# A change to a kernel

A Trainium2 kernel in Tile. Each change is traced through the code before it is run; then its result is given, and at the end why.

## The reference

~~~python
import numpy as np
import jax
import jax.numpy as jnp
def _softmax(x, axis=-1):
    return jax.nn.softmax(x, axis=axis)
def _gelu(x):
    return jax.nn.gelu(x, approximate=True)
def _silu(x):
    return jax.nn.silu(x)
def _sigmoid(x):
    return jax.nn.sigmoid(x)
def _layernorm(x, axis=-1, eps=1e-05):
    m = jnp.mean(x, axis=axis, keepdims=True)
    v = jnp.var(x, axis=axis, keepdims=True)
    return (x - m) / jnp.sqrt(v + eps)
def _scatter_add(tgt, idx, src, axis=0):
    return tgt.at[idx].add(src)
def _segment_sum(src, seg, n):
    return jax.ops.segment_sum(src, seg, n)
kernel_name = 'mk_flamingo_gated_d1_seqx_r8_c08aa6'
def setup_inputs(seed: int=0):
    np.random.seed(seed)
    _w = jnp.asarray
    def _rec_inputs():
        import jax
        import jax.numpy as jnp
        _rk = jax.random.key(seed)
        x = -0.000125 + 0.9999 * jax.random.normal(jax.random.fold_in(_rk, 1), (128, 64, 128), jnp.float32)
        _lenS = 64 - jax.random.randint(jax.random.fold_in(_rk, 7), (128,), 0, max(1, 64 // 4) + 1, jnp.int32)
        _lenS2 = 64 - jax.random.randint(jax.random.fold_in(_rk, 8), (128,), 0, max(1, 64 // 4) + 1, jnp.int32)
        _ctx_1024P = jax.random.normal(jax.random.fold_in(_rk, 11), (128, 16, 128), jnp.float32)
        _ctx_1024c = jax.random.dirichlet(jax.random.fold_in(_rk, 511), 0.3 * jnp.ones((16,), jnp.float32), (128, 64))
        _ctx_1024t = jnp.einsum('bsk,bkd->bsd', _ctx_1024c, _ctx_1024P)
        _ctx_1024t = _ctx_1024t * jax.lax.rsqrt(jnp.mean(jnp.square(_ctx_1024t)) + 1e-12) * 0.953939
        ctx_1024 = -1.52775e-05 + 0.999936 * (_ctx_1024t + 0.3 * jax.random.normal(jax.random.fold_in(_rk, 611), (128, 64, 128), jnp.float32))
        _g = jax.random.normal(jax.random.fold_in(_rk, 9001), (2, 1), jnp.float32)
        _g = jnp.sign(_g) * jnp.maximum(jnp.abs(_g), 1.0) + (_g == 0) * 1.0
        g_xattn = _g[0]
        g_ffn = _g[1]
        return (x, ctx_1024, g_xattn, g_ffn)
    x, ctx_1024, g_xattn, g_ffn = _rec_inputs()
    def _L0_xattn_setup():
        import jax, jax.numpy as jnp
        import numpy as np
        import math
        NHEADS = 16
        CAUSAL = True
        NEG_INF = -1e+18
        key = jax.random.key(seed)
        kq, kk, kv = jax.random.split(key, 3)
        B, S, D = (4, 1024, 128)
        q = jax.random.normal(kq, (B, S, D), dtype=jnp.float32)
        k = jax.random.normal(kk, (B, S, D), dtype=jnp.float32)
        v = jax.random.normal(kv, (B, S, D), dtype=jnp.float32)
        return {'q': q, 'k': k, 'v': v}
    _L0_xattn_all = _L0_xattn_setup()
    _L0_xattn_in = {k: v for k, v in _L0_xattn_all.items() if k in ()}
    del _L0_xattn_all
    def _L0_ffn_setup():
        import jax, jax.numpy as jnp
        import numpy as np
        D, H, E, K, S = (128, 256, 8, 2, 1)
        B, L = (4, 256)
        key = jax.random.key(seed)
        ks = jax.random.split(key, 9)
        std = 0.02
        return {'x': jax.random.normal(ks[0], (B, L, D), dtype=jnp.float32), 'router_w': jax.random.normal(ks[1], (E, D), dtype=jnp.float32) * std, 'experts_bias': jnp.zeros((E,), dtype=jnp.float32), 'w1': jax.random.normal(ks[2], (E, D, H), dtype=jnp.float32) * std, 'w3': jax.random.normal(ks[3], (E, D, H), dtype=jnp.float32) * std, 'w2': jax.random.normal(ks[4], (E, H, D), dtype=jnp.float32) * std, 'sw1': jax.random.normal(ks[5], (S, D, H), dtype=jnp.float32) * std, 'sw3': jax.random.normal(ks[6], (S, D, H), dtype=jnp.float32) * std, 'sw2': jax.random.normal(ks[7], (S, H, D), dtype=jnp.float32) * std}
    _L0_ffn_all = _L0_ffn_setup()
    _L0_ffn_in = {k: v for k, v in _L0_ffn_all.items() if k in ('router_w', 'experts_bias', 'w1', 'w3', 'w2', 'sw1', 'sw3', 'sw2')}
    del _L0_ffn_all
    return {'x': x, 'ctx_1024': ctx_1024, 'g_xattn': g_xattn, 'g_ffn': g_ffn, 'L0_ffn_router_w': _L0_ffn_in['router_w'], 'L0_ffn_experts_bias': _L0_ffn_in['experts_bias'], 'L0_ffn_w1': _L0_ffn_in['w1'], 'L0_ffn_w3': _L0_ffn_in['w3'], 'L0_ffn_w2': _L0_ffn_in['w2'], 'L0_ffn_sw1': _L0_ffn_in['sw1'], 'L0_ffn_sw3': _L0_ffn_in['sw3'], 'L0_ffn_sw2': _L0_ffn_in['sw2']}
def reference(x, ctx_1024, g_xattn, g_ffn, L0_ffn_router_w, L0_ffn_experts_bias, L0_ffn_w1, L0_ffn_w3, L0_ffn_w2, L0_ffn_sw1, L0_ffn_sw3, L0_ffn_sw2):
    import jax
    import jax.numpy as jnp
    def _L0_xattn_ref(q, k, v):
        import jax, jax.numpy as jnp
        import numpy as np
        import math
        NHEADS = 16
        CAUSAL = True
        NEG_INF = -1e+18
        B, S, D = q.shape
        hd = D // NHEADS
        qh = q.reshape(B, S, NHEADS, hd)
        kh = k.reshape(B, S, NHEADS, hd)
        vh = v.reshape(B, S, NHEADS, hd)
        scores = jnp.einsum('bsqd,bskd->bsqk', qh, kh) / math.sqrt(hd)
        if CAUSAL:
            mask = jnp.tril(jnp.ones((NHEADS, NHEADS), dtype=bool))
            scores = jnp.where(mask, scores, jnp.asarray(NEG_INF, scores.dtype))
        attn = jax.nn.softmax(scores, axis=-1)
        out = jnp.einsum('bsqk,bskd->bsqd', attn, vh)
        return out.reshape(B, S, D)
    def _L0_ffn_ref(x, router_w, experts_bias, w1, w3, w2, sw1, sw3, sw2):
        import jax, jax.numpy as jnp
        import numpy as np
        D, H, E, K, S = (128, 256, 8, 2, 1)
        B, L = (4, 256)
        b, l, d = x.shape
        xf = x.reshape(-1, d)
        sg = jnp.einsum('td,sdh->tsh', xf, sw1)
        su = jnp.einsum('td,sdh->tsh', xf, sw3)
        shared_out = jnp.einsum('tsh,shd->td', jax.nn.silu(sg) * su, sw2)
        logits = xf @ router_w.T + experts_bias
        rw, sel = jax.lax.top_k(logits, K)
        rw = jax.nn.softmax(rw.astype(jnp.float32), axis=-1).astype(x.dtype)
        cw = (jax.nn.one_hot(sel, E, dtype=x.dtype) * rw[..., None]).sum(axis=1)
        g = jnp.einsum('td,edh->teh', xf, w1)
        u = jnp.einsum('td,edh->teh', xf, w3)
        eo = jax.nn.silu(g) * u
        moe_out = jnp.einsum('te,teh,ehd->td', cw, eo, w2)
        return (moe_out + shared_out).reshape(b, l, d)
    x = x + jnp.tanh(g_xattn[0]) * _L0_xattn_ref(_layernorm(x, axis=-1), ctx_1024, ctx_1024)
    x = x + jnp.tanh(g_ffn[0]) * _L0_ffn_ref(_layernorm(x, axis=-1), L0_ffn_router_w, L0_ffn_experts_bias, L0_ffn_w1, L0_ffn_w3, L0_ffn_w2, L0_ffn_sw1, L0_ffn_sw3, L0_ffn_sw2)
    return x
_drawn_inputs = setup_inputs
def setup_inputs(seed=0):
    import zlib
    import numpy as np
    out = dict(_drawn_inputs(seed))
    spreads = {'L0_ffn_experts_bias': (0.0, 0.8)}
    factors = {'L0_ffn_router_w': 8.0,
     'L0_ffn_w1': 8.0,
     'L0_ffn_w3': 8.0,
     'L0_ffn_w2': 8.0,
     'L0_ffn_sw1': 8.0,
     'L0_ffn_sw3': 8.0,
     'L0_ffn_sw2': 8.0}
    for name, (base, spread) in spreads.items():
        noise = np.random.default_rng([zlib.crc32(name.encode()), seed]).standard_normal(out[name].shape)
        drawn = base * np.exp(spread * noise) if base else spread * noise
        out[name] = jnp.asarray(drawn.astype(out[name].dtype))
    for name, factor in factors.items():
        out[name] = (out[name] * factor).astype(out[name].dtype)
    return out
~~~

## The kernel

This version passes the check below.

~~~python
import math
from contextlib import ExitStack
import concourse.bass as bass
import concourse.tile as tile
from concourse import mybir
from concourse.masks import make_identity
from concourse._compat import with_exitstack
FP = mybir.dt.float32
AF = mybir.ActivationFunctionType
ALU = mybir.AluOpType
AX = mybir.AxisListType
PSUM = bass.MemoryType.PSUM
P = 128
D = 128
H = 256
E = 8
NH = 16
HD = D // NH
J = 4
G = P * J
QB = 4
NB = NH // QB
NKS = [QB * (b + 1) for b in range(NB)]
OFFS = [sum(QB * n for n in NKS[:b]) for b in range(NB)]
NS = sum(QB * n for n in NKS)
EPS = 1e-5
NEG_INF = -1e18
LOWEST = -3e38
@with_exitstack
def kernel_body(
    ctx: ExitStack,
    tc: tile.TileContext,
    x: bass.AP,
    ctx_in: bass.AP,
    g_xattn: bass.AP,
    g_ffn: bass.AP,
    router_w: bass.AP,
    experts_bias: bass.AP,
    w1: bass.AP,
    w3: bass.AP,
    w2: bass.AP,
    sw1: bass.AP,
    sw3: bass.AP,
    sw2: bass.AP,
    out: bass.AP,
):
    nc = tc.nc
    B, L, _ = x.shape
    NG = B * L // G
    xg = x.rearrange("b l d -> (b l) d").rearrange("(g p j) d -> g p j d", p=P, j=J)
    cg = ctx_in.rearrange("b l d -> (b l) d").rearrange("(g p j) d -> g p j d", p=P, j=J)
    og = out.rearrange("b l d -> (b l) d").rearrange("(g p j) d -> g p j d", p=P, j=J)
    const = ctx.enter_context(tc.tile_pool(name="const", bufs=1))
    io = ctx.enter_context(tc.tile_pool(name="io", bufs=3))
    att = ctx.enter_context(tc.tile_pool(name="att", bufs=2))
    big = ctx.enter_context(tc.tile_pool(name="big", bufs=2))
    small = ctx.enter_context(tc.tile_pool(name="small", bufs=3))
    ffn = ctx.enter_context(tc.tile_pool(name="ffn", bufs=3))
    ps_up = ctx.enter_context(tc.tile_pool(name="ps_up", bufs=2, space=PSUM))
    ps_dn = ctx.enter_context(tc.tile_pool(name="ps_dn", bufs=2, space=PSUM))
    ps_m = ctx.enter_context(tc.tile_pool(name="ps_m", bufs=2, space=PSUM))
    loaded = {}
    def load(g):
        xt = io.tile([P, J, D], FP, tag="xt", name=f"xt_{g}")
        ct = io.tile([P, J, D], FP, tag="ct", name=f"ct_{g}")
        nc.sync.dma_start(out=xt, in_=xg[g])
        nc.sync.dma_start(out=ct, in_=cg[g])
        loaded[g] = (xt, ct)
    load(0)
    rw = const.tile([E, D], FP, name="rw")
    nc.scalar.dma_start(out=rw, in_=router_w)
    gx = const.tile([P, 1], FP, name="gx")
    nc.scalar.dma_start(out=gx, in_=g_xattn.partition_broadcast(P))
    gf = const.tile([P, 1], FP, name="gf")
    nc.scalar.dma_start(out=gf, in_=g_ffn.partition_broadcast(P))
    eb = const.tile([P, E], FP, name="eb")
    nc.scalar.dma_start(out=eb, in_=experts_bias.partition_broadcast(P))
    w1s = const.tile([P, E + 1, H], FP, name="w1s")
    w3s = const.tile([P, E + 1, H], FP, name="w3s")
    w2s = const.tile([P, E + 1, H // P, D], FP, name="w2s")
    nc.scalar.dma_start(out=w1s[:, E, :], in_=sw1[0])
    nc.scalar.dma_start(out=w3s[:, E, :], in_=sw3[0])
    nc.scalar.dma_start(out=w2s[:, E], in_=sw2[0].rearrange("(c p) d -> p c d", p=P))
    for lo in range(0, E, 4):
        hi = lo + 4
        nc.scalar.dma_start(out=w1s[:, lo:hi, :], in_=w1[lo:hi].rearrange("e d h -> d e h"))
        nc.scalar.dma_start(out=w3s[:, lo:hi, :], in_=w3[lo:hi].rearrange("e d h -> d e h"))
        for e in range(lo, hi):
            nc.sync.dma_start(out=w2s[:, e], in_=w2[e].rearrange("(c p) d -> p c d", p=P))
    ident = const.tile([P, P], FP, name="ident")
    make_identity(nc, ident)
    mhalf = const.tile([P, J], FP, name="mhalf")
    nc.gpsimd.memset(mhalf, -0.5)
    rank = const.tile([P, E], FP, name="rank")
    for e in range(E):
        nc.gpsimd.memset(rank[:, e : e + 1], float(E - e))
    later = const.tile([P, QB, QB], FP, name="later")
    later_f = later.rearrange("p q k -> p (q k)")
    nc.gpsimd.memset(later_f, 0.0)
    nc.gpsimd.affine_select(
        out=later_f,
        in_=later_f,
        pattern=[[1, QB], [-1, QB]],
        compare_op=ALU.is_ge,
        fill=NEG_INF,
        base=0,
        channel_multiplier=0,
    )
    later_b = later.unsqueeze(1).to_broadcast([P, J, QB, QB])
    tgx = const.tile([P, 1], FP, name="tgx")
    nc.scalar.activation(tgx, gx, AF.Tanh)
    tgf = const.tile([P, 1], FP, name="tgf")
    nc.scalar.activation(tgf, gf, AF.Tanh)
    rwT = const.tile([P, E], FP, name="rwT")
    rwp = ps_m.tile([P, E], FP, tag="psm", name="rwp")
    nc.tensor.transpose(rwp, rw, ident[:E, :E])
    nc.vector.tensor_copy(rwT, rwp)
    rank_b = rank.unsqueeze(1).to_broadcast([P, J, E])
    eb_b = eb.unsqueeze(1).to_broadcast([P, J, E])
    def layernorm(dst, src, g, which):
        st = small.tile([P, J, 6], FP, tag=f"st{which}", name=f"st{which}_{g}")
        mv = small.tile([P, J, 2], FP, tag=f"mv{which}", name=f"mv{which}_{g}")
        for j in range(J):
            nc.vector.bn_stats(st[:, j, :], src[:, j, :])
        for j in range(J):
            nc.vector.bn_aggr(mv[:, j, :], st[:, j, :])
        ve = small.tile([P, J], FP, tag=f"ve{which}", name=f"ve{which}_{g}")
        nc.vector.tensor_scalar(ve, mv[:, :, 1], EPS, None, ALU.add)
        rs = small.tile([P, J], FP, tag=f"rs{which}", name=f"rs{which}_{g}")
        nc.gpsimd.tensor_tensor(rs, ve, mhalf, ALU.pow)
        for j in range(J):
            nc.vector.tensor_scalar(
                dst[:, j, :], src[:, j, :], mv[:, j, 0:1], rs[:, j : j + 1],
                ALU.subtract, ALU.mult,
            )
    ready = {}
    def prepare(g):
        xt, ct = loaded.pop(g)
        if g + 1 < NG:
            load(g + 1)
        q = att.tile([P, J, D], FP, tag="q", name=f"q_{g}")
        layernorm(q, xt, g, "a")
        vT = att.tile([P, J, HD, NH], FP, tag="vT", name=f"vT_{g}")
        nc.scalar.copy(vT, ct.rearrange("p j (k d) -> p j d k", d=HD))
        yield
        pr = big.tile([P, J, NS * HD], FP, tag="pr", name=f"pr_{g}")
        for j in range(J):
            for b, nk in enumerate(NKS):
                nc.vector.tensor_tensor(
                    pr[:, j, OFFS[b] * HD : (OFFS[b] + QB * nk) * HD].rearrange(
                        "p (q k d) -> p q k d", q=QB, d=HD
                    ),
                    q[:, j, b * QB * HD : (b + 1) * QB * HD]
                    .rearrange("p (q d) -> p q d", d=HD)
                    .unsqueeze(2)
                    .to_broadcast([P, QB, nk, HD]),
                    ct[:, j, : nk * HD]
                    .rearrange("p (k d) -> p k d", d=HD)
                    .unsqueeze(1)
                    .to_broadcast([P, QB, nk, HD]),
                    ALU.mult,
                )
            yield
        s = att.tile([P, J, NS], FP, tag="s", name=f"s_{g}")
        nc.vector.tensor_reduce(
            s.rearrange("p j n -> p (j n)"),
            pr.rearrange("p j (n d) -> p (j n) d", d=HD),
            AX.X,
            ALU.add,
        )
        yield
        def rows(t, b):
            return t[:, :, OFFS[b] : OFFS[b] + QB * NKS[b]].rearrange(
                "p j (q k) -> p j q k", q=QB
            )
        for b, nk in enumerate(NKS):
            diag = rows(s, b)[:, :, :, nk - QB : nk]
            nc.gpsimd.tensor_tensor(diag, diag, later_b, ALU.add)
        mx = small.tile([P, J, NH], FP, tag="mx", name=f"mx_{g}")
        for b, nk in enumerate(NKS):
            nc.vector.tensor_reduce(mx[:, :, b * QB : (b + 1) * QB], rows(s, b), AX.X, ALU.max)
        for b, nk in enumerate(NKS):
            nc.vector.tensor_tensor(
                rows(s, b),
                rows(s, b),
                mx[:, :, b * QB : (b + 1) * QB].unsqueeze(3).to_broadcast([P, J, QB, nk]),
                ALU.subtract,
            )
        pe = att.tile([P, J, NS], FP, tag="pe", name=f"pe_{g}")
        nc.scalar.activation(pe, s, AF.Exp, scale=1.0 / math.sqrt(HD))
        yield
        den = small.tile([P, J, NH], FP, tag="den", name=f"den_{g}")
        for b, nk in enumerate(NKS):
            nc.vector.tensor_reduce(den[:, :, b * QB : (b + 1) * QB], rows(pe, b), AX.X, ALU.add)
        rd = small.tile([P, J, NH], FP, tag="rd", name=f"rd_{g}")
        nc.vector.reciprocal(rd, den)
        nc.vector.tensor_scalar(rd, rd, tgx, None, ALU.mult)
        o = att.tile([P, J, D], FP, tag="o", name=f"o_{g}")
        pv = big.tile([P, J * NS * HD], FP, tag="pr", name=f"pv_{g}")
        for b, nk in enumerate(NKS):
            n = QB * HD * nk
            base = J * OFFS[b] * HD
            for j in range(J):
                nc.vector.tensor_tensor(
                    pv[:, base + j * n : base + (j + 1) * n].rearrange(
                        "p (q d k) -> p q d k", q=QB, d=HD
                    ),
                    pe[:, j, OFFS[b] : OFFS[b] + QB * nk]
                    .rearrange("p (q k) -> p q k", q=QB)
                    .unsqueeze(2)
                    .to_broadcast([P, QB, HD, nk]),
                    vT[:, j, :, :nk].unsqueeze(1).to_broadcast([P, QB, HD, nk]),
                    ALU.mult,
                )
            nc.vector.tensor_reduce(
                o[:, :, b * QB * HD : (b + 1) * QB * HD],
                pv[:, base : base + J * n].rearrange("p (j m k) -> p j m k", j=J, k=nk),
                AX.X,
                ALU.add,
            )
            yield
        o16 = o.rearrange("p j (h d) -> p (j h) d", d=HD)
        nc.vector.tensor_tensor(
            o16,
            o16,
            rd.rearrange("p j h -> p (j h)").unsqueeze(2).to_broadcast([P, J * NH, HD]),
            ALU.mult,
        )
        x1 = io.tile([P, J, D], FP, tag="x1", name=f"x1_{g}")
        nc.gpsimd.tensor_tensor(x1, o, xt, ALU.add)
        yield
        xn = att.tile([P, J, D], FP, tag="xn", name=f"xn_{g}")
        layernorm(xn, x1, g, "b")
        tp = ps_m.tile([P, J, P], FP, tag="psm", name=f"tp_{g}")
        for j in range(J):
            nc.tensor.transpose(tp[:, j, :], xn[:, j, :], ident)
        xT = att.tile([P, J, P], FP, tag="xT", name=f"xT_{g}")
        nc.scalar.copy(xT, tp)
        yield
        lp = ps_m.tile([P, J, E], FP, tag="psm", name=f"lp_{g}")
        for j in range(J):
            nc.tensor.matmul(lp[:, j, :], xT[:, j, :], rwT, start=True, stop=True)
        def r8(name):
            return small.tile([P, J, E], FP, tag=name, name=f"{name}_{g}")
        def r1(name):
            return small.tile([P, J], FP, tag=name, name=f"{name}_{g}")
        def wide(t):
            return t.unsqueeze(2).to_broadcast([P, J, E])
        lg = r8("lg")
        nc.vector.tensor_tensor(lg, lp, eb_b, ALU.add)
        def best(src, n):
            m, eq, r, sel = r1(f"m{n}"), r8(f"eq{n}"), r1(f"r{n}"), r8(f"sel{n}")
            nc.vector.tensor_reduce(m, src, AX.X, ALU.max)
            nc.vector.tensor_tensor(eq, src, wide(m), ALU.is_equal)
            nc.vector.tensor_tensor(eq, eq, rank_b, ALU.mult)
            nc.vector.tensor_reduce(r, eq, AX.X, ALU.max)
            nc.vector.tensor_tensor(sel, wide(r), rank_b, ALU.is_equal)
            return m, sel
        m1, sel1 = best(lg, 1)
        lg2 = r8("lg2")
        nc.vector.scalar_tensor_tensor(lg2, sel1, LOWEST, lg, ALU.mult, ALU.add)
        m2, sel2 = best(lg2, 2)
        df, ex, w_1, w_2 = r1("df"), r1("ex"), r1("w_1"), r1("w_2")
        nc.vector.tensor_tensor(df, m2, m1, ALU.subtract)
        nc.scalar.activation(ex, df, AF.Exp)
        nc.vector.tensor_scalar(w_1, ex, 1.0, None, ALU.add)
        nc.vector.reciprocal(w_1, w_1)
        nc.vector.tensor_scalar(w_1, w_1, tgf, None, ALU.mult)
        nc.vector.tensor_tensor(w_2, w_1, ex, ALU.mult)
        cw = r8("cw")
        nc.vector.tensor_tensor(sel1, sel1, wide(w_1), ALU.mult)
        nc.vector.tensor_tensor(sel2, sel2, wide(w_2), ALU.mult)
        nc.vector.tensor_tensor(cw, sel1, sel2, ALU.add)
        ready[g] = (x1, xT, cw)
        yield
    def up(g, e):
        x1, xT, cw = ready[g]
        rhs = xT.rearrange("p j t -> p (j t)")
        h = ffn.tile([P, H // P, G], FP, tag="h", name=f"h_{g}_{e}")
        for c in range(H // P):
            gp = ps_up.tile([P, G], FP, tag="gp", name=f"gp_{g}_{e}_{c}")
            nc.tensor.matmul(gp, w1s[:, e, c * P : (c + 1) * P], rhs, start=True, stop=True)
            upp = ps_up.tile([P, G], FP, tag="upp", name=f"up_{g}_{e}_{c}")
            nc.tensor.matmul(upp, w3s[:, e, c * P : (c + 1) * P], rhs, start=True, stop=True)
            sg = ffn.tile([P, G], FP, tag="sg", name=f"sg_{g}_{e}_{c}")
            nc.scalar.activation(sg, gp, AF.Silu)
            nc.vector.tensor_tensor(h[:, c, :], sg, upp, ALU.mult)
        return h
    acc = {}
    def down(g, e, h):
        x1, xT, cw = ready[g]
        op = ps_dn.tile([P, J, D], FP, tag="op", name=f"op_{g}_{e}")
        for j in range(J):
            for c in range(H // P):
                nc.tensor.matmul(
                    op[:, j, :],
                    h[:, c, j * P : (j + 1) * P],
                    w2s[:, e, c, :],
                    start=(c == 0),
                    stop=(c == H // P - 1),
                )
        if e == E:
            acc[g] = io.tile([P, J, D], FP, tag="acc", name=f"acc_{g}")
            nc.vector.scalar_tensor_tensor(acc[g], op, tgf, x1, ALU.mult, ALU.add)
            return
        for j in range(J):
            nc.vector.scalar_tensor_tensor(
                acc[g][:, j, :], op[:, j, :], cw[:, j, e : e + 1], acc[g][:, j, :],
                ALU.mult, ALU.add,
            )
        if e == E - 1:
            nc.sync.dma_start(out=og[g], in_=acc.pop(g))
    order = [E, *range(E)]
    for _ in prepare(0):
        pass
    pending = None
    for g in range(NG):
        parts = prepare(g + 1) if g + 1 < NG else iter(())
        for e in order:
            h = up(g, e)
            if pending is not None:
                down(*pending)
            pending = (g, e, h)
            for _ in range(2):
                next(parts, None)
        for _ in parts:
            pass
    down(*pending)
_INS = [
    "x", "ctx_1024", "g_xattn", "g_ffn", "L0_ffn_router_w", "L0_ffn_experts_bias",
    "L0_ffn_w1", "L0_ffn_w3", "L0_ffn_w2", "L0_ffn_sw1", "L0_ffn_sw3", "L0_ffn_sw2",
]
_OUTS = [((128, 64, 128), "float32")]
def kernel(**inputs):
    import numpy as _np
    import concourse.bacc as _bacc
    import concourse.tile as _tile
    from concourse import mybir as _mybir
    from concourse.bass_utils import run_bass_kernel_spmd as _run
    nc = _bacc.Bacc("TRN2", target_bir_lowering=False, num_devices=1)
    arrays, args = {}, []
    for name in _INS:
        a = _np.ascontiguousarray(inputs[name])
        arrays[f"in_{name}_dram"] = a
        args.append(
            nc.dram_tensor(
                f"in_{name}_dram", a.shape, _mybir.dt.from_np(a.dtype), kind="ExternalInput"
            ).ap()
        )
    for i, (shape, dtype) in enumerate(_OUTS):
        dt = _mybir.dt.from_np(_np.dtype(dtype))
        args.append(nc.dram_tensor(f"out_{i}_dram", shape, dt, kind="ExternalOutput").ap())
    with _tile.TileContext(nc) as tc:
        kernel_body(tc, *args)
    r = _run(nc, [arrays], core_ids=[0])
    got = tuple(r.results[0][f"out_{i}_dram"] for i in range(len(_OUTS)))
    return got[0]
~~~

## The check

Each version is built for the chip and then run in the instruction-level simulator with its race detector on. The run must end, and the outputs must be finite and agree with the reference within bounds. A version can fail by a data race, a semaphore race, a deadlock, NaN or inf, wrong values, a read of memory that it has not written, or a refusal by the build. The simulator fills memory that was never written with NaN and refuses most reads of bytes that still belong to an earlier tile. Tile gives a tile its slot at its first write; tiles of one tag take their slots in the order in which the code first writes them, while other ready work may be reordered; a deadlock over slots is found when the kernel is built.

## Change 1, to the kernel above

~~~diff
--- before.py
+++ after.py
@@ -6,18 +6,22 @@
 from concourse.masks import make_identity
 from concourse._compat import with_exitstack
 FP = mybir.dt.float32
+I32 = mybir.dt.int32
 AF = mybir.ActivationFunctionType
 ALU = mybir.AluOpType
 AX = mybir.AxisListType
 PSUM = bass.MemoryType.PSUM
+DRAM = bass.MemoryType.DRAM
 P = 128
 D = 128
 H = 256
 E = 8
+K = 2
 NH = 16
 HD = D // NH
 J = 4
 G = P * J
+KJ = K * J
 QB = 4
 NB = NH // QB
 NKS = [QB * (b + 1) for b in range(NB)]
@@ -26,6 +30,8 @@
 EPS = 1e-5
 NEG_INF = -1e18
 LOWEST = -3e38
+STAGES = [5, 4, 4, 3]
+WW = 2 * H + (H // P) * D
 @with_exitstack
 def kernel_body(
     ctx: ExitStack,
@@ -47,15 +53,19 @@
     nc = tc.nc
     B, L, _ = x.shape
     NG = B * L // G
+    assert sum(STAGES) == NG
     xg = x.rearrange("b l d -> (b l) d").rearrange("(g p j) d -> g p j d", p=P, j=J)
     cg = ctx_in.rearrange("b l d -> (b l) d").rearrange("(g p j) d -> g p j d", p=P, j=J)
     og = out.rearrange("b l d -> (b l) d").rearrange("(g p j) d -> g p j d", p=P, j=J)
     const = ctx.enter_context(tc.tile_pool(name="const", bufs=1))
+    dram = ctx.enter_context(tc.tile_pool(name="dram", bufs=1, space=DRAM))
     io = ctx.enter_context(tc.tile_pool(name="io", bufs=3))
     att = ctx.enter_context(tc.tile_pool(name="att", bufs=2))
     big = ctx.enter_context(tc.tile_pool(name="big", bufs=2))
     small = ctx.enter_context(tc.tile_pool(name="small", bufs=3))
-    ffn = ctx.enter_context(tc.tile_pool(name="ffn", bufs=3))
+    ffn = ctx.enter_context(tc.tile_pool(name="ffn", bufs=2))
+    wts = ctx.enter_context(tc.tile_pool(name="wts", bufs=3))
+    plans = ctx.enter_context(tc.tile_pool(name="plans", bufs=1))
     ps_up = ctx.enter_context(tc.tile_pool(name="ps_up", bufs=2, space=PSUM))
     ps_dn = ctx.enter_context(tc.tile_pool(name="ps_dn", bufs=2, space=PSUM))
     ps_m = ctx.enter_context(tc.tile_pool(name="ps_m", bufs=2, space=PSUM))
@@ -75,22 +85,31 @@
     nc.scalar.dma_start(out=gf, in_=g_ffn.partition_broadcast(P))
     eb = const.tile([P, E], FP, name="eb")
     nc.scalar.dma_start(out=eb, in_=experts_bias.partition_broadcast(P))
-    w1s = const.tile([P, E + 1, H], FP, name="w1s")
-    w3s = const.tile([P, E + 1, H], FP, name="w3s")
-    w2s = const.tile([P, E + 1, H // P, D], FP, name="w2s")
-    nc.scalar.dma_start(out=w1s[:, E, :], in_=sw1[0])
-    nc.scalar.dma_start(out=w3s[:, E, :], in_=sw3[0])
-    nc.scalar.dma_start(out=w2s[:, E], in_=sw2[0].rearrange("(c p) d -> p c d", p=P))
-    for lo in range(0, E, 4):
-        hi = lo + 4
-        nc.scalar.dma_start(out=w1s[:, lo:hi, :], in_=w1[lo:hi].rearrange("e d h -> d e h"))
-        nc.scalar.dma_start(out=w3s[:, lo:hi, :], in_=w3[lo:hi].rearrange("e d h -> d e h"))
-        for e in range(lo, hi):
-            nc.sync.dma_start(out=w2s[:, e], in_=w2[e].rearrange("(c p) d -> p c d", p=P))
+    w1s = const.tile([P, H], FP, name="w1s")
+    w3s = const.tile([P, H], FP, name="w3s")
+    w2s = const.tile([P, H // P, D], FP, name="w2s")
+    nc.scalar.dma_start(out=w1s, in_=sw1[0])
+    nc.scalar.dma_start(out=w3s, in_=sw3[0])
+    nc.scalar.dma_start(out=w2s, in_=sw2[0].rearrange("(c p) d -> p c d", p=P))
+    wall = dram.tile([E, P, WW], FP, name="wall")
+    nc.scalar.dma_start(out=wall[:, :, 0:H], in_=w1)
+    nc.scalar.dma_start(out=wall[:, :, H : 2 * H], in_=w3)
+    for c in range(H // P):
+        nc.scalar.dma_start(
+            out=wall[:, :, 2 * H + c * D : 2 * H + (c + 1) * D], in_=w2[:, c * P : (c + 1) * P, :]
+        )
     ident = const.tile([P, P], FP, name="ident")
     make_identity(nc, ident)
     mhalf = const.tile([P, J], FP, name="mhalf")
     nc.gpsimd.memset(mhalf, -0.5)
+    ones = const.tile([P, P], FP, name="ones")
+    nc.gpsimd.memset(ones, 1.0)
+    before = const.tile([P, P], FP, name="before")
+    nc.gpsimd.memset(before, 1.0)
+    nc.gpsimd.affine_select(
+        out=before, in_=before, pattern=[[1, P]], compare_op=ALU.is_gt, fill=0.0,
+        base=0, channel_multiplier=-1,
+    )
     rank = const.tile([P, E], FP, name="rank")
     for e in range(E):
         nc.gpsimd.memset(rank[:, e : e + 1], float(E - e))
@@ -107,6 +126,9 @@
         channel_multiplier=0,
     )
     later_b = later.unsqueeze(1).to_broadcast([P, J, QB, QB])
+    chain = const.tile([P, E, KJ + 1], FP, name="chain")
+    nc.gpsimd.memset(chain, 1.0)
+    nc.gpsimd.memset(chain[:, :, 0:1], 0.0)
     tgx = const.tile([P, 1], FP, name="tgx")
     nc.scalar.activation(tgx, gx, AF.Tanh)
     tgf = const.tile([P, 1], FP, name="tgf")
@@ -117,6 +139,37 @@
     nc.vector.tensor_copy(rwT, rwp)
     rank_b = rank.unsqueeze(1).to_broadcast([P, J, E])
     eb_b = eb.unsqueeze(1).to_broadcast([P, J, E])
+    base = const.tile([P, NG, J, D], FP, name="base")
+    mm = const.tile([P, NG, E, KJ + 1], FP, name="mm")
+    wt12 = const.tile([P, NG, K, J], FP, name="wt12")
+    slot_in = const.tile([P, NG, KJ], I32, name="slot_in")
+    slot_f = const.tile([P, NG, KJ], FP, name="slot_f")
+    slot_out = const.tile([P, NG, KJ], I32, name="slot_out")
+    stage_of, first, groups = {}, [], []
+    for s, n in enumerate(STAGES):
+        first.append(len(stage_of))
+        groups.append(list(range(len(stage_of), len(stage_of) + n)))
+        for g in groups[s]:
+            stage_of[g] = s
+    CAP = [n * G for n in STAGES]
+    NBK = [2 * n * G // P + E - 1 for n in STAGES]
+    NBK = [n + n % 2 for n in NBK]
+    xs = [dram.tile([E * CAP[s] + NBK[s] * P, D], FP, name=f"xs{s}") for s in range(len(STAGES))]
+    ys = [dram.tile([NBK[s] * P, D], FP, name=f"ys{s}") for s in range(len(STAGES))]
+    MMAX = max(CAP) // P
+    NBMAX = max(NBK)
+    iota_i = const.tile([P, max(NBMAX, MMAX)], I32, name="iota_i")
+    nc.gpsimd.iota(iota_i, pattern=[[1, max(NBMAX, MMAX)]], base=0, channel_multiplier=0)
+    bidx = const.tile([P, NBMAX], FP, name="bidx")
+    nc.vector.tensor_copy(bidx, iota_i[:, :NBMAX])
+    full = const.tile([P, MMAX], FP, name="full")
+    nc.vector.tensor_scalar(full, iota_i[:, :MMAX], float(P), None, ALU.mult)
+    eidx = const.tile([P, E], FP, name="eidx")
+    nc.vector.tensor_scalar(eidx, rank, -1.0, float(E), ALU.mult, ALU.add)
+    eoff = {}
+    for cap in sorted(set(CAP)):
+        eoff[cap] = const.tile([P, E], FP, name=f"eoff{cap}")
+        nc.vector.tensor_scalar(eoff[cap], eidx, float(cap), None, ALU.mult)
     def layernorm(dst, src, g, which):
         st = small.tile([P, J, 6], FP, tag=f"st{which}", name=f"st{which}_{g}")
         mv = small.tile([P, J, 2], FP, tag=f"mv{which}", name=f"mv{which}_{g}")
@@ -133,8 +186,8 @@
                 dst[:, j, :], src[:, j, :], mv[:, j, 0:1], rs[:, j : j + 1],
                 ALU.subtract, ALU.mult,
             )
-    ready = {}
     def prepare(g):
+        s = stage_of[g]
         xt, ct = loaded.pop(g)
         if g + 1 < NG:
             load(g + 1)
@@ -161,9 +214,9 @@
                     ALU.mult,
                 )
             yield
-        s = att.tile([P, J, NS], FP, tag="s", name=f"s_{g}")
+        sc = att.tile([P, J, NS], FP, tag="s", name=f"s_{g}")
         nc.vector.tensor_reduce(
-            s.rearrange("p j n -> p (j n)"),
+            sc.rearrange("p j n -> p (j n)"),
             pr.rearrange("p j (n d) -> p (j n) d", d=HD),
             AX.X,
             ALU.add,
@@ -174,20 +227,20 @@
                 "p j (q k) -> p j q k", q=QB
             )
         for b, nk in enumerate(NKS):
-            diag = rows(s, b)[:, :, :, nk - QB : nk]
+            diag = rows(sc, b)[:, :, :, nk - QB : nk]
             nc.gpsimd.tensor_tensor(diag, diag, later_b, ALU.add)
         mx = small.tile([P, J, NH], FP, tag="mx", name=f"mx_{g}")
         for b, nk in enumerate(NKS):
-            nc.vector.tensor_reduce(mx[:, :, b * QB : (b + 1) * QB], rows(s, b), AX.X, ALU.max)
+            nc.vector.tensor_reduce(mx[:, :, b * QB : (b + 1) * QB], rows(sc, b), AX.X, ALU.max)
         for b, nk in enumerate(NKS):
             nc.vector.tensor_tensor(
-                rows(s, b),
-                rows(s, b),
+                rows(sc, b),
+                rows(sc, b),
                 mx[:, :, b * QB : (b + 1) * QB].unsqueeze(3).to_broadcast([P, J, QB, nk]),
                 ALU.subtract,
             )
         pe = att.tile([P, J, NS], FP, tag="pe", name=f"pe_{g}")
-        nc.scalar.activation(pe, s, AF.Exp, scale=1.0 / math.sqrt(HD))
+        nc.scalar.activation(pe, sc, AF.Exp, scale=1.0 / math.sqrt(HD))
         yield
         den = small.tile([P, J, NH], FP, tag="den", name=f"den_{g}")
         for b, nk in enumerate(NKS):
@@ -199,10 +252,10 @@
         pv = big.tile([P, J * NS * HD], FP, tag="pr", name=f"pv_{g}")
         for b, nk in enumerate(NKS):
             n = QB * HD * nk
-            base = J * OFFS[b] * HD
+            at = J * OFFS[b] * HD
             for j in range(J):
                 nc.vector.tensor_tensor(
-                    pv[:, base + j * n : base + (j + 1) * n].rearrange(
+                    pv[:, at + j * n : at + (j + 1) * n].rearrange(
                         "p (q d k) -> p q d k", q=QB, d=HD
                     ),
                     pe[:, j, OFFS[b] : OFFS[b] + QB * nk]
@@ -214,7 +267,7 @@
                 )
             nc.vector.tensor_reduce(
                 o[:, :, b * QB * HD : (b + 1) * QB * HD],
-                pv[:, base : base + J * n].rearrange("p (j m k) -> p j m k", j=J, k=nk),
+                pv[:, at : at + J * n].rearrange("p (j m k) -> p j m k", j=J, k=nk),
                 AX.X,
                 ALU.add,
             )
@@ -229,7 +282,7 @@
         x1 = io.tile([P, J, D], FP, tag="x1", name=f"x1_{g}")
         nc.gpsimd.tensor_tensor(x1, o, xt, ALU.add)
         yield
-        xn = att.tile([P, J, D], FP, tag="xn", name=f"xn_{g}")
+        xn = io.tile([P, J, D], FP, tag="xn", name=f"xn_{g}")
         layernorm(xn, x1, g, "b")
         tp = ps_m.tile([P, J, P], FP, tag="psm", name=f"tp_{g}")
         for j in range(J):
@@ -248,84 +301,245 @@
             return t.unsqueeze(2).to_broadcast([P, J, E])
         lg = r8("lg")
         nc.vector.tensor_tensor(lg, lp, eb_b, ALU.add)
-        def best(src, n):
-            m, eq, r, sel = r1(f"m{n}"), r8(f"eq{n}"), r1(f"r{n}"), r8(f"sel{n}")
+        hot = mm[:, g, :, 1:]
+        def best(src, k):
+            m, eq, r = r1(f"m{k}"), r8(f"eq{k}"), r1(f"r{k}")
+            sel = hot[:, :, k * J : (k + 1) * J].rearrange("p e j -> p j e")
             nc.vector.tensor_reduce(m, src, AX.X, ALU.max)
             nc.vector.tensor_tensor(eq, src, wide(m), ALU.is_equal)
             nc.vector.tensor_tensor(eq, eq, rank_b, ALU.mult)
             nc.vector.tensor_reduce(r, eq, AX.X, ALU.max)
             nc.vector.tensor_tensor(sel, wide(r), rank_b, ALU.is_equal)
             return m, sel
-        m1, sel1 = best(lg, 1)
+        m1, sel1 = best(lg, 0)
         lg2 = r8("lg2")
         nc.vector.scalar_tensor_tensor(lg2, sel1, LOWEST, lg, ALU.mult, ALU.add)
-        m2, sel2 = best(lg2, 2)
-        df, ex, w_1, w_2 = r1("df"), r1("ex"), r1("w_1"), r1("w_2")
+        m2, sel2 = best(lg2, 1)
+        yield
+        cs = small.tile([P, E, KJ + 1], FP, tag="cs", name=f"cs_{g}")
+        if g == first[s]:
+            nc.gpsimd.memset(mm[:, g, :, 0:1], 0.0)
+        nc.vector.tensor_tensor_scan(
+            cs.rearrange("p e i -> p (e i)"),
+            chain.rearrange("p e i -> p (e i)"),
+            mm[:, g].rearrange("p e i -> p (e i)"),
+            0.0,
+            ALU.mult,
+            ALU.add,
+        )
+        if g != groups[s][-1]:
+            nc.vector.tensor_copy(mm[:, g + 1, :, 0:1], cs[:, :, KJ : KJ + 1])
+        else:
+            counted[s] = cs
+        pos = ps_m.tile([P, E, KJ], FP, tag="psm", name=f"pos_{g}")
+        nc.tensor.matmul(pos, before, hot, start=True, stop=False)
+        nc.tensor.matmul(pos, ones, cs[:, :, 0:KJ], start=False, stop=True)
+        at = small.tile([P, KJ, E], FP, tag="at", name=f"at_{g}")
+        nc.vector.tensor_tensor(
+            at,
+            pos.rearrange("p e i -> p i e"),
+            eoff[CAP[s]].unsqueeze(1).to_broadcast([P, KJ, E]),
+            ALU.add,
+        )
+        nc.vector.tensor_tensor(at, at, hot.rearrange("p e i -> p i e"), ALU.mult)
+        nc.vector.tensor_reduce(slot_f[:, g, :], at, AX.X, ALU.add)
+        nc.vector.tensor_copy(slot_in[:, g, :], slot_f[:, g, :])
+        for k in range(K):
+            for j in range(J):
+                i = k * J + j
+                put = nc.gpsimd.indirect_dma_start(
+                    out=xs[s][:, :],
+                    out_offset=bass.IndirectOffsetOnAxis(ap=slot_in[:, g, i : i + 1], axis=0),
+                    in_=xn[:, j, :],
+                    in_offset=None,
+                )
+                tc.declare_no_dep(put.ins, group=f"put{s}", reason="disjoint rows")
+                tc.add_to_no_dep_group(f"put{s}", put.ins)
+                puts.setdefault(s, []).append(put.ins)
+        yield
+        df, ex, w_1 = r1("df"), r1("ex"), r1("w_1")
         nc.vector.tensor_tensor(df, m2, m1, ALU.subtract)
         nc.scalar.activation(ex, df, AF.Exp)
         nc.vector.tensor_scalar(w_1, ex, 1.0, None, ALU.add)
         nc.vector.reciprocal(w_1, w_1)
-        nc.vector.tensor_scalar(w_1, w_1, tgf, None, ALU.mult)
-        nc.vector.tensor_tensor(w_2, w_1, ex, ALU.mult)
-        cw = r8("cw")
-        nc.vector.tensor_tensor(sel1, sel1, wide(w_1), ALU.mult)
-        nc.vector.tensor_tensor(sel2, sel2, wide(w_2), ALU.mult)
-        nc.vector.tensor_tensor(cw, sel1, sel2, ALU.add)
-        ready[g] = (x1, xT, cw)
-        yield
-    def up(g, e):
-        x1, xT, cw = ready[g]
+        nc.vector.tensor_scalar(wt12[:, g, 0, :], w_1, tgf, None, ALU.mult)
+        nc.vector.tensor_tensor(wt12[:, g, 1, :], wt12[:, g, 0, :], ex, ALU.mult)
+        yield
         rhs = xT.rearrange("p j t -> p (j t)")
-        h = ffn.tile([P, H // P, G], FP, tag="h", name=f"h_{g}_{e}")
+        h = ffn.tile([P, H // P, G], FP, tag="hs", name=f"hs_{g}")
         for c in range(H // P):
-            gp = ps_up.tile([P, G], FP, tag="gp", name=f"gp_{g}_{e}_{c}")
-            nc.tensor.matmul(gp, w1s[:, e, c * P : (c + 1) * P], rhs, start=True, stop=True)
-            upp = ps_up.tile([P, G], FP, tag="upp", name=f"up_{g}_{e}_{c}")
-            nc.tensor.matmul(upp, w3s[:, e, c * P : (c + 1) * P], rhs, start=True, stop=True)
-            sg = ffn.tile([P, G], FP, tag="sg", name=f"sg_{g}_{e}_{c}")
+            gp = ps_up.tile([P, G], FP, tag="gp", name=f"gp_{g}_{c}")
+            nc.tensor.matmul(gp, w1s[:, c * P : (c + 1) * P], rhs, start=True, stop=True)
+            up = ps_up.tile([P, G], FP, tag="up", name=f"up_{g}_{c}")
+            nc.tensor.matmul(up, w3s[:, c * P : (c + 1) * P], rhs, start=True, stop=True)
+            sg = ffn.tile([P, G], FP, tag="sg", name=f"sg_{g}_{c}")
             nc.scalar.activation(sg, gp, AF.Silu)
-            nc.vector.tensor_tensor(h[:, c, :], sg, upp, ALU.mult)
-        return h
-    acc = {}
-    def down(g, e, h):
-        x1, xT, cw = ready[g]
-        op = ps_dn.tile([P, J, D], FP, tag="op", name=f"op_{g}_{e}")
+            nc.vector.tensor_tensor(h[:, c, :], sg, up, ALU.mult)
+        yield
+        op = ps_dn.tile([P, J, D], FP, tag="op", name=f"op_{g}")
         for j in range(J):
             for c in range(H // P):
                 nc.tensor.matmul(
                     op[:, j, :],
                     h[:, c, j * P : (j + 1) * P],
-                    w2s[:, e, c, :],
+                    w2s[:, c, :],
                     start=(c == 0),
                     stop=(c == H // P - 1),
                 )
-        if e == E:
-            acc[g] = io.tile([P, J, D], FP, tag="acc", name=f"acc_{g}")
-            nc.vector.scalar_tensor_tensor(acc[g], op, tgf, x1, ALU.mult, ALU.add)
-            return
-        for j in range(J):
-            nc.vector.scalar_tensor_tensor(
-                acc[g][:, j, :], op[:, j, :], cw[:, j, e : e + 1], acc[g][:, j, :],
-                ALU.mult, ALU.add,
-            )
-        if e == E - 1:
-            nc.sync.dma_start(out=og[g], in_=acc.pop(g))
-    order = [E, *range(E)]
-    for _ in prepare(0):
-        pass
-    pending = None
-    for g in range(NG):
-        parts = prepare(g + 1) if g + 1 < NG else iter(())
-        for e in order:
-            h = up(g, e)
-            if pending is not None:
-                down(*pending)
-            pending = (g, e, h)
-            for _ in range(2):
-                next(parts, None)
-        for _ in parts:
+        nc.vector.scalar_tensor_tensor(base[:, g], op, tgf, x1, ALU.mult, ALU.add)
+        yield
+    counted, puts, table = {}, {}, {}
+    def plan(s):
+        cap, nb = CAP[s], NBK[s]
+        cp = ps_m.tile([P, E], FP, tag="psm", name=f"cp_{s}")
+        nc.tensor.matmul(cp, ones, counted[s][:, :, KJ], start=True, stop=True)
+        cnt = plans.tile([P, E], FP, tag="cnt", name=f"cnt_{s}")
+        nc.scalar.copy(cnt, cp)
+        m = cap // P
+        over = plans.tile([P, E, MMAX], FP, tag="over", name=f"over_{s}")[:, :, :m]
+        nc.vector.tensor_tensor(
+            over,
+            cnt.unsqueeze(2).to_broadcast([P, E, m]),
+            full[:, :m].unsqueeze(1).to_broadcast([P, E, m]),
+            ALU.is_gt,
+        )
+        nbe = plans.tile([P, E], FP, tag="nbe", name=f"nbe_{s}")
+        nc.vector.tensor_reduce(nbe, over, AX.X, ALU.add)
+        cum = plans.tile([P, E], FP, tag="cum", name=f"cum_{s}")
+        nc.vector.tensor_tensor_scan(cum, ones[:, :E], nbe, 0.0, ALU.mult, ALU.add)
+        ge = plans.tile([P, NBMAX, E], FP, tag="ge", name=f"ge_{s}")[:, :nb]
+        cum_b = cum.unsqueeze(1).to_broadcast([P, nb, E])
+        nc.vector.tensor_tensor(
+            ge, bidx[:, :nb].unsqueeze(2).to_broadcast([P, nb, E]), cum_b, ALU.is_ge
+        )
+        be = plans.tile([P, NBMAX], FP, tag="be", name=f"be_{s}")[:, :nb]
+        nc.vector.tensor_reduce(be, ge, AX.X, ALU.add)
+        nc.vector.tensor_tensor(ge, ge, cum_b, ALU.mult)
+        bs = plans.tile([P, NBMAX], FP, tag="bs", name=f"bs_{s}")[:, :nb]
+        nc.vector.tensor_reduce(bs, ge, AX.X, ALU.max)
+        nc.vector.tensor_tensor(bs, bidx[:, :nb], bs, ALU.subtract)
+        nc.vector.tensor_scalar(bs, bs, float(P), None, ALU.mult)
+        tab = plans.tile([P, 2, NBMAX], I32, tag="tab", name=f"tab_{s}")
+        nc.vector.scalar_tensor_tensor(tab[:, 0, :nb], be, float(cap), bs, ALU.mult, ALU.add)
+        nc.vector.tensor_scalar(tab[:, 1, :nb], be, float(E - 1), None, ALU.min)
+        table[s] = tab
+        dl = plans.tile([P, E], FP, tag="dl", name=f"dl_{s}")
+        nc.vector.tensor_tensor(dl, cum, nbe, ALU.subtract)
+        nc.vector.tensor_scalar(dl, dl, float(P), None, ALU.mult)
+        nc.vector.tensor_tensor(dl, dl, eoff[cap], ALU.subtract)
+        n, g0 = STAGES[s], first[s]
+        sh = plans.tile([P, max(STAGES), KJ, E], FP, tag="sh", name=f"sh_{s}")[:, :n]
+        for g in groups[s]:
+            nc.vector.tensor_tensor(
+                sh[:, g - g0],
+                mm[:, g, :, 1:].rearrange("p e i -> p i e"),
+                dl.unsqueeze(1).to_broadcast([P, KJ, E]),
+                ALU.mult,
+            )
+        sr = plans.tile([P, max(STAGES), KJ], FP, tag="sr", name=f"sr_{s}")[:, :n]
+        nc.vector.tensor_reduce(sr, sh, AX.X, ALU.add)
+        nc.vector.tensor_tensor(
+            slot_out[:, g0 : g0 + n, :], sr, slot_f[:, g0 : g0 + n, :], ALU.add
+        )
+    def block_pair(s, b):
+        xb = wts.tile([P, 2, D], FP, tag="xb", name=f"xb_{s}_{b}")
+        wb = wts.tile([P, 2, WW], FP, tag="wb", name=f"wb_{s}_{b}")
+        tab = table[s]
+        for i in range(2):
+            row = nc.sync.value_load(
+                tab[0:1, 0, b + i : b + i + 1], min_val=0, max_val=E * CAP[s] + (NBK[s] - 1) * P
+            )
+            e = nc.sync.value_load(tab[0:1, 1, b + i : b + i + 1], min_val=0, max_val=E - 1)
+            got = nc.sync.dma_start(out=xb[:, i, :], in_=xs[s][bass.ds(row, P), :])
+            for put in puts[s]:
+                tc.add_manual_dep(
+                    got.ins, put.name,
+                    mybir.DependencyInfo(mybir.DependencyClass.Sync, mybir.DependencyReason.DATA),
+                    reason="dispatched rows",
+                )
+            nc.sync.dma_start(
+                out=wb[:, i, :], in_=wall[bass.ds(e, 1), :, :].rearrange("o p w -> (o p) w")
+            )
+        tp = ps_m.tile([P, 2, P], FP, tag="psm", name=f"tb_{s}_{b}")
+        for i in range(2):
+            nc.tensor.transpose(tp[:, i, :], xb[:, i, :], ident)
+        xbT = ffn.tile([P, 2, P], FP, tag="xbT", name=f"xbT_{s}_{b}")
+        nc.scalar.copy(xbT, tp)
+        yield
+        gp = ps_up.tile([P, 2, H // P, P], FP, tag="gp", name=f"gb_{s}_{b}")
+        up = ps_up.tile([P, 2, H // P, P], FP, tag="up", name=f"ub_{s}_{b}")
+        for o, at in ((gp, 0), (up, H)):
+            for i in range(2):
+                for c in range(H // P):
+                    nc.tensor.matmul(
+                        o[:, i, c, :],
+                        wb[:, i, at + c * P : at + (c + 1) * P],
+                        xbT[:, i, :],
+                        start=True,
+                        stop=True,
+                    )
+        sg = ffn.tile([P, 2, H // P, P], FP, tag="sg", name=f"sb_{s}_{b}")
+        nc.scalar.activation(sg, gp, AF.Silu)
+        h = ffn.tile([P, 2, H // P, P], FP, tag="hb", name=f"hb_{s}_{b}")
+        nc.vector.tensor_tensor(h, sg, up, ALU.mult)
+        yield
+        op = ps_dn.tile([P, 2, D], FP, tag="op", name=f"ob_{s}_{b}")
+        for i in range(2):
+            for c in range(H // P):
+                nc.tensor.matmul(
+                    op[:, i, :],
+                    h[:, i, c, :],
+                    wb[:, i, 2 * H + c * D : 2 * H + (c + 1) * D],
+                    start=(c == 0),
+                    stop=(c == H // P - 1),
+                )
+        yb = ffn.tile([P, 2, D], FP, tag="yb", name=f"yb_{s}_{b}")
+        nc.scalar.copy(yb, op)
+        nc.scalar.dma_start(
+            out=ys[s][b * P : (b + 2) * P, :].rearrange("(i p) d -> p i d", p=P), in_=yb
+        )
+        yield
+    def combine(g):
+        s = stage_of[g]
+        yg = ffn.tile([P, KJ, D], FP, tag="yg", name=f"yg_{g}")
+        for i in range(KJ):
+            nc.gpsimd.indirect_dma_start(
+                out=yg[:, i, :],
+                out_offset=None,
+                in_=ys[s][:, :],
+                in_offset=bass.IndirectOffsetOnAxis(ap=slot_out[:, g, i : i + 1], axis=0),
+            )
+        acc = base[:, g]
+        for j in range(J):
+            for k in range(K):
+                nc.vector.scalar_tensor_tensor(
+                    acc[:, j, :], yg[:, k * J + j, :], wt12[:, g, k, j : j + 1], acc[:, j, :],
+                    ALU.mult, ALU.add,
+                )
+        nc.sync.dma_start(out=og[g], in_=acc)
+        yield
+    def routed(s):
+        plan(s)
+        yield
+        for b in range(0, NBK[s], 2):
+            yield from block_pair(s, b)
+        for g in groups[s]:
+            yield from combine(g)
+    PARTS = 15
+    for s in range(len(STAGES) + 1):
+        fg = [p for g in (groups[s] if s < len(STAGES) else []) for p in [g]]
+        bg = routed(s - 1) if s > 0 else iter(())
+        nbg = (1 + 3 * NBK[s - 1] // 2 + STAGES[s - 1]) if s > 0 else 0
+        total = max(1, PARTS * len(fg))
+        done = want = 0.0
+        for g in fg:
+            for _ in prepare(g):
+                want += nbg / total
+                while done < want:
+                    done += 1
+                    next(bg, None)
+        for _ in bg:
             pass
-    down(*pending)
 _INS = [
     "x", "ctx_1024", "g_xattn", "g_ffn", "L0_ffn_router_w", "L0_ffn_experts_bias",
     "L0_ffn_w1", "L0_ffn_w3", "L0_ffn_w2", "L0_ffn_sw1", "L0_ffn_sw3", "L0_ffn_sw2",
~~~

### Trace

1. The hunks in order.
 - Constants: `K=2`, `KJ=8`, `STAGES=[5,4,4,3]`, `WW=768`.
 - Pools: `dram` is added, `ffn` goes to 2 buffers, and `wts` (3) and `plans` (1) are new.
 - Weights: SBUF keeps only the shared expert. The routed weights are copied into the DRAM tile `wall` [8,128,768].
 - New constants: `ones`, `before`, `chain`, `base`, `mm`, `wt12`, `slot_in`, `slot_f`, `slot_out`, iota tables, and the DRAM tiles `xs{s}` and `ys{s}`.
 - `prepare`: renames `s` to `sc`, moves `xn` to `io`, writes the selections into `mm`, computes slots, scatters rows of `xn` into `xs`, and runs the shared expert into `base`.
 - `plan`, `block_pair`, `combine` and `routed` are new, with a driver that interleaves them.

2. Shapes of the stages. For n=5, CAP is 2560 and NBK is 40+7=47, rounded to 48. For n=4, CAP is 2048 and NBK is 39, rounded to 40. For n=3, CAP is 1536 and NBK is 31, rounded to 32. `xs0` has 8·2560+48·128=26624 rows. The stages sum to 16, and NG=8192/512=16, so the assert holds.

3. Is the slot number right? `before` keeps 1 where t-p>0, so its matmul counts lower partitions in the same column. `chain` is 0 at column 0 of each expert, so the scan restarts there with the carry `mm[:, g, :, 0:1]`. `cs[:, :, 0:KJ]` is then the carry plus the earlier columns. `ones` sums it over partitions. For the first trip the carry is memset to 0 at `g == first[s]`. For a middle trip `mm[:, g + 1, :, 0:1]` receives `cs[:, :, KJ]`. The last group leaves it in `counted[s]`. Columns 1 to 8 of `mm` are written by both `best` calls before the scan. Each (token, choice) gets a distinct slot e·CAP+rank, exact in fp32 and converted to int32 by `tensor_copy`.

4. Is `counted[s]` alive in `plan`? Tag `cs` has three buffers. The first yield of `prepare` in the next stage makes `want` positive and runs `plan`, before that group creates its own `cs`. Its matmul is therefore traced before the slot can be reused.

5. PSUM: `gp` and `up` take four banks, `op` two and `psm` two, making eight. `gb` is 2·2·128=512 fp32, exactly one bank. In `pos`, start then stop cover the same 64 columns. In `op`, each c pair closes before the next column range begins, so a later `first_mm` clears bits that no open group needs. GpSimd touches SBUF and DRAM only.

6. SBUF space per partition: const is about 45.5 KB (`base` 32768, `mm` 4608), io 24576, att 26624, big 40960, small about 7 KB, ffn 28672, wts 21504 and plans about 5 KB. That is near 195 KiB, against the roughly 208 KiB in the Trainium skill's SBUF page. The gap is more than 5 KiB, so space closes.

7. `plan`: `over` counts i with cnt>128·i, which is ceil(cnt/128). `cum` is inclusive. `be` counts experts whose `cum` is at most b, and `bs` becomes 128·(b-start). The row is be·cap+bs. If b is at or past the last used block, `be`=8, and the row is 8·cap+128·(b-cum[7]), at most 8·cap+47·128 for stage 0. Adding 128 rows reaches 26624, in bounds. `tab[:, 1]` clamps e to 7. `slot_out` is slot+start·128-e·cap, which agrees with the rows that `ys` stores. The indices are sound.

8. Order of scatter and block load. The puts sit in a no-dependence group for disjoint rows, and step 3 shows the rows are disjoint. The load carries `tc.add_manual_dep(got.ins, put.name, ...)` with class Sync for every put of the stage, which asks for completion rather than queue order. That agrees with the Trainium skill's "DMA: Bandwidth & Descriptors", where the completion semaphore is the ordering for dependent DMAs. How the race detector treats dynamic rows, or what else `declare_no_dep` drops, is not in the printed lines.

9. Who writes every byte that `got` reads? The only writer of `xs[s]` is the indirect DMA in `prepare`. Stage 0 scatters 5·512·2=5120 rows into 26624. The load always takes `bass.ds(row, P)`, a full 128 rows. If expert 0 received 650 rows, its sixth block would start at 640 and read 640 to 767, of which 650 to 767 were never written. No memset or DMA fills `xs` beforehand.

10. Could every count happen to be a multiple of 128, leaving no partial block? Even then 5120/128=40 blocks are used and NBK is 48, so blocks 40 to 47 have `be`=8. They read rows from 8·2560=20480 upward. No slot reaches there, since e is at most 7 and the rank is below CAP. With partial blocks at most 47 are used, so block 47 always reads the tail. The unwritten read is certain on every schedule and every routing. `for b in range(0, NBK[s], 2)` has no condition to skip it.

11. Does the content matter later? `xb` is transposed on TensorE against `ident`, then passes through `Silu` and the product into `yb` and `ys`. If NaN rows are only moved, they stay in their own token columns, and `combine` gathers only rows with real slots, so the final output could be finite. If the transpose multiplies, as in `in.T @ identity`, NaN·0 spreads across a partial block into real tokens. Either way the load into `xb` reads NaN rows.

12. Remaining places. `wall` is fully written: columns 0:256, 256:512, 512:640, 640:768. `ys` is written for all NBK blocks before the gathers. `base[:, g]` and `wt12` are written in `prepare`, a stage before `combine`. `tab` in a one-buffer pool is rewritten only after the previous background is drained by `for _ in bg`. No slot cycle shows: tiles that survive a yield have their consumers in the same generator and separate tags.

13. Weighing. The arithmetic, space, banks and orders hold. The certain fault is the load from `xs` of rows that nothing wrote, met first in the partial or tail blocks of stage 0. It ranks above any doubt on the no-dependence group. The forecast is a refusal for a read of unwritten memory, with NaN on the way as the close alternative name for it. A pass remains possible only if the simulator lets such DRAM rows flow through unused columns.

Verdict before the run: it reads memory that it has not written, or goes out of bounds (chance of passing: 30 in 100).

### Result

The version produced NaN or inf.

~~~text
NonfiniteError: xs0_156 has 8448 nan elements, 51.5625%
~~~

## Trying a fix

Step 9 found it. In the message, 8448 of 16384 elements is 66 of the 128 rows of one `bass.ds(row, P)` load from `xs0`: a block with 62 scattered rows. Every `xs` needs finite rows first, completed before its scatters.

~~~diff
--- before.py
+++ after.py
@@ -157,4 +157,17 @@
     xs = [dram.tile([E * CAP[s] + NBK[s] * P, D], FP, name=f"xs{s}") for s in range(len(STAGES))]
     ys = [dram.tile([NBK[s] * P, D], FP, name=f"ys{s}") for s in range(len(STAGES))]
+    zrows = base.rearrange("p g j d -> p (g j) d")
+    nc.gpsimd.memset(zrows, 0.0)
+    fills = {}
+    for s in range(len(STAGES)):
+        nr = E * CAP[s] // P + NBK[s]
+        fills[s] = []
+        for lo in range(0, nr, NG * J):
+            n = min(NG * J, nr - lo)
+            fill = nc.sync.dma_start(
+                out=xs[s][lo * P : (lo + n) * P, :].rearrange("(p r) d -> p r d", p=P),
+                in_=zrows[:, :n, :],
+            )
+            fills[s].append(fill.ins)
     MMAX = max(CAP) // P
     NBMAX = max(NBK)
@@ -356,4 +369,10 @@
                 tc.declare_no_dep(put.ins, group=f"put{s}", reason="disjoint rows")
                 tc.add_to_no_dep_group(f"put{s}", put.ins)
+                for fill in fills[s]:
+                    tc.add_manual_dep(
+                        put.ins, fill.name,
+                        mybir.DependencyInfo(mybir.DependencyClass.Sync, mybir.DependencyReason.DATA),
+                        reason="zeroed rows",
+                    )
                 puts.setdefault(s, []).append(put.ins)
         yield
~~~

Twelve DMAs cover all rows of the four `xs` tiles with zeros taken from `base`, which costs no extra SBUF and is overwritten only after they have read it. Each scatter waits for its stage's fills, so real rows survive and padding stays finite through `Silu`. The new risk is the no-dependence group's handling of the added edges; a race or wrong value that the NaN hid may also show. A pass is more likely than not. Chance of passing: 76 in 100.

The patched version passed the check.

The run confirms that finite rows in `xs` remove the failure; the patched version was not run on a chip. The patch cures the fault. It adds some order: every fill reads the first rows of `base`, so the write of `base[:, 0]` waits for all twelve, later stages' included, and each scatter waits for its whole stage's fills. No run tested the added manual edges alone.

## Why change 1 failed

The deciding rule comes from the task's check: never-written memory holds NaN. Before the change the expert matmuls read SBUF tiles whose every element had been written, and no scratch was filled by row count.

Chip harm is unclear (not run). Surplus rows become token columns whose results `combine` never gathers. Stale DRAM could reach real tokens only if it held NaN or inf and the transpose multiplied it through.

The trace in hindsight. Steps 9 and 10 decided it, and they hold. Step 13's headline, "a refusal for a read of unwritten memory", is not what was reported: the run named NaN, the close alternative that the same step gave. The verdict line's "or goes out of bounds" was wrong too, and step 7 had already shown the rows in bounds. Step 12's blanket reason, that tiles which survive a yield have their consumers in the same generator, is too wide: `plan` reads the `cs` tile of `counted[s]`, and `xt` and `ct` are loaded in one `prepare` and read in the next. Its "separate tags" is too wide as well, since `pr` and `pv` both live across yields and share the tag `pr`. Step 7's "at or past the last used block" is off by one: `be` is 8 only from block `cum[7]` on, the first block after the last used one. Recounted and sound: 26624 rows, 5120 scattered rows, at most 47 used blocks, and 26624 as an upper bound on the end of the last row range (at least 40 blocks are used, so the real end is at most 20480 + 8·128 = 21504).

Step 11's conditional about the transpose stays open, since the patched version feeds it zeros in place of NaN. Step 8's doubt about the no-dependence group rested on unseen builder behaviour; the patched version keeps that group, adds explicit edges from each scatter to its fills, and passed the simulator.

To carry over. When a change scatters a data-dependent number of rows into a scratch and reads it back in fixed-size blocks, check who writes the remainder of each partial block and every row of the surplus blocks.
